# A change to a kernel

A Trainium2 kernel in raw Bass. Each change is traced through the code before it is run; then its result is given, and at the end why.

## The inputs

The reference program's inputs, by name, type and shape:

~~~text
dense_ctx: float32 [1024, 16]
ids: int32 [1024, 39]
tbl_0: float32 [12500, 16]
tbl_1: float32 [12500, 16]
tbl_2: float32 [125000, 16]
tbl_3: float32 [12500, 16]
tbl_4: float32 [1000, 16]
tbl_5: float32 [1250, 16]
tbl_6: float32 [1250, 16]
tbl_7: float32 [12500, 16]
tbl_8: float32 [1250, 16]
tbl_9: float32 [12500, 16]
tbl_10: float32 [125000, 16]
tbl_11: float32 [125000, 16]
tbl_12: float32 [12500, 16]
tbl_13: float32 [1000, 16]
tbl_14: float32 [125000, 16]
tbl_15: float32 [125000, 16]
tbl_16: float32 [125000, 16]
tbl_17: float32 [1000, 16]
tbl_18: float32 [125000, 16]
tbl_19: float32 [1250, 16]
tbl_20: float32 [1250, 16]
tbl_21: float32 [12500, 16]
tbl_22: float32 [1000, 16]
tbl_23: float32 [1000, 16]
tbl_24: float32 [1000, 16]
tbl_25: float32 [1000, 16]
tbl_26: float32 [12500, 16]
tbl_27: float32 [125000, 16]
tbl_28: float32 [1250, 16]
tbl_29: float32 [125000, 16]
tbl_30: float32 [1000, 16]
tbl_31: float32 [1250, 16]
tbl_32: float32 [1000, 16]
tbl_33: float32 [12500, 16]
tbl_34: float32 [12500, 16]
tbl_35: float32 [12500, 16]
tbl_36: float32 [1250, 16]
tbl_37: float32 [1250, 16]
tbl_38: float32 [125000, 16]
W_top1: float32 [400, 512]
b_top1: float32 [512]
W_top2: float32 [512, 256]
b_top2: float32 [256]
W_top3: float32 [256, 1]
L0_rec_f0: float32 [1521, 128]
L0_rec_f1: float32 [4992, 128]
L0_rec_f2: float32 [4992, 128]
~~~

## The kernel

This version passes the check below. Parts that the changes do not touch are left out, as marked.

~~~python
import concourse.bass as bass
from concourse import mybir
from contextlib import ExitStack
FP32 = mybir.dt.float32
F32R = mybir.dt.float32r
I32 = mybir.dt.int32
ALU = mybir.AluOpType
ACT = mybir.ActivationFunctionType
AX = mybir.AxisListType
B, F, D, H = 1024, 39, 16, 128
N1, N2, ND = 512, 256, 16
P = 128
BLK_B = P // D
TILE_B = 4 * BLK_B
QUADS = B // P
TILES, BLOCKS = 4, 16
COLS = 4 * P
REP = 3
FX = F + 1
SPARE = P - REP * F
PAIRK = 7
FULL = PAIRK - 1
WHOLE_SHIFTS = REP * FULL
END_FIELDS, END_SHIFTS = 10, 4
END = END_FIELDS * END_SHIFTS
LAST_ROWS = REP * END
X_AT = 320
X_LOADS, END_LOADS, PARTNER_LOADS, WIDE_STORES, DIAG_LOADS = REP + 1, REP, REP + 1 + REP, 2, BLK_B
PIECES = 10
A_PIECES = [0, 2, 4, 6, 8]
D_PIECES = [1, 3, 5, 7, 9]
D_OPS = sum(min(4, F - 4 * q) for q in D_PIECES)
PARTS = 4 * len(A_PIECES)
WARM_UP = 14
TREE = 3
BANKS = 4
S_PAIR = [3 + 4 * k for k in range(PAIRK)]
S_HIGH = [x + 1 for x in S_PAIR]
S_LOW = [x + 2 for x in S_PAIR]
S_SUM = [x + 7 for x in S_PAIR]
S_XBANK = 1
S_XEND = S_PAIR[FULL - 1] + 2
S_X = 17
G_LAG = 3
G_STEP = {10 * n + 32: (0, n) for n in range(4, BLOCKS - G_LAG)}
G_STEP.update({49: (0, 0), 53: (0, 1), 60: (0, 2), 64: (0, 3), 2: (1, 13), 12: (1, 14), 22: (1, 15)})
L3_STEP = 4
S_L3 = range(39, 39 + (F + L3_STEP - 1) // L3_STEP)
S_L3_COPY = 49
S_H1 = range(79, 79 + N1 // P)
S_RELU1 = range(83, 85)
S_H2 = range(119, 119 + N2 // P)
S_RELU2 = 122
S_Y = 159
Q_HALVE, Q_FINISH = 7, 8
LAST_HALVE, LAST_FINISH = [1, 7], [2, 8]
CURS = 3
FIELDS = 4
GATHERS = (F + FIELDS - 1) // FIELDS
WIDE = F + 20
def rows_of(k):
    return P if k < FULL else LAST_ROWS
def g_made(u, at):
    late = [s for s, (back, _) in G_STEP.items() if s < at and (back == 0 or u > 0)]
    return max(0, u * BLOCKS - G_LAG) + len(late)
def x_turned(u, at):
    return min(QUADS * TILES, u * TILES + 1 + len([i for i in range(TILES) if 4 * PIECES * i + S_X <= at]))
def cin_kernel(nc, t, out):
    ctx = ExitStack()
    with ctx:
        def sb(name, shape, dt=FP32):
            return ctx.enter_context(nc.sbuf_tensor(name, shape, dt))
        def bank(name):
            return ctx.enter_context(nc.psum_tensor(name, [P, 512], FP32))
        def sem(name):
            return ctx.enter_context(nc.semaphore(name))
# ... lines 77 to 95 left out
        x_end = [sb(f"x_end{i}", [LAST_ROWS, COLS]) for i in range(2)]
        partners = [sb(f"partners{i}", [P, PAIRK, COLS]) for i in range(2)]
# ... lines 98 to 104 left out
        x_diag = [sb(f"x_diag{i}", [P, 4, BLK_B, FX]) for i in range(2)]
        G = sb("G", [P, TILES, FX, TILE_B])
# ... lines 107 to 112 left out
        x_bank = bank("x_bank")
# ... lines 114 to 129 left out
        x_wide = t["x_wide"]
# ... lines 131 to 141 left out
        gathered = [sem(f"gathered{i}") for i in range(2)]
        rows_ready = sem("rows_ready")
        ones_set = sem("ones_set")
        x_rep_loaded = [sem(f"x_rep_loaded{i}") for i in range(2)]
        x_end_loaded = [sem(f"x_end_loaded{i}") for i in range(2)]
        transposed = sem("transposed")
        x_cols_ready = sem("x_cols_ready")
        x_bank_ready = sem("x_bank_ready")
        first_partners = sem("first_partners")
        rows_stored = sem("rows_stored")
        wide_stored = sem("wide_stored")
        partners_loaded = [sem(f"partners_loaded{i}") for i in range(2)]
        pairs_ready = sem("pairs_ready")
        pairs_hi_ready = sem("pairs_hi_ready")
        pairs_lo_ready = sem("pairs_lo_ready")
        pairs_used = sem("pairs_used")
        cur1_hi_ready = sem("cur1_hi_ready")
        cur1_lo_ready = sem("cur1_lo_ready")
        sum1_ready = sem("sum1_ready")
        l2d_ready = sem("l2d_ready")
        l2a_ready = sem("l2a_ready")
        acc_done = sem("acc_done")
        prod_done = sem("prod_done")
        tree_done = sem("tree_done")
        halved = sem("halved")
        cur2_ready = sem("cur2_ready")
        diag_cleared = sem("diag_cleared")
        x_diag_loaded = [sem(f"x_diag_loaded{i}") for i in range(2)]
        g_ready = sem("g_ready")
# ... lines 171 to 189 left out
        def wait(eng, s, value):
            if not isinstance(value, int) or value > 0:
                eng.wait_ge(s, value)
        def value(eng, v):
            if not isinstance(v, int):
                eng.compute_val(v)
            return v
        def over_quads(eng, quad):
            for u in range(QUADS):
                quad(u, u == 0, u == QUADS - 1)
        @block.sync
        def _(sp):
# ... lines 202 to 206 left out
            sp.dma_start(w0_swapped, t["w0_swapped"].rearrange("(k p) m -> p k m", p=P)).then_inc(w0_loaded, 16)
            for (part, cols), loaded in zip(w1_raw, w1_loaded):
                sp.dma_start(part, t["w1"][cols, :].rearrange("(f g) m -> g f m", g=H)).then_inc(loaded, 16)
            sp.dma_start(shift_rows, t["shift_rows"]).then_inc(const_loaded, 16)
            def store_tile(tile, i):
                gathers = value(sp, (tile - i % 2) * GATHERS * 8 + GATHERS * 16)
                flat = x_wide[bass.ds(tile, 1), :, :]
                src = emb[i % 2]
                sp.wait_ge(gathered[i % 2], gathers)
                whole = bass.AP(flat.tensor, flat.offset, [[D, P], [FIELDS * COLS, GATHERS], [1, D]])
                sp.dma_start(whole, src[:]).then_inc(rows_stored, 16)
                some = bass.AP(flat.tensor, flat.offset + (F + 1) * COLS, [[D, (FIELDS - 1) * TILE_B], [1, D]])
                sp.dma_start(some, src[TILE_B:P, 0, :]).then_inc(wide_stored, 16)
                more = bass.AP(flat.tensor, flat.offset + (F + FIELDS) * COLS, [[D, P], [FIELDS * COLS, 4], [1, D]])
                sp.dma_start(more, src[:, 1:5, :]).then_inc(wide_stored, 16)
            def load_x(tile, i):
                wait(sp, pairs_ready, (tile - 1) * PAIRK)
                wait(sp, x_cols_ready, tile - 1)
                sp.wait_ge(rows_stored, (tile + 1) * 16)
                first = x_wide[bass.ds(tile, 1), 0:F, :].rearrange("o r c -> (o r) c")
                for r in range(REP):
                    sp.dma_start(x_rep[i % 2][r * F:(r + 1) * F, :], first).then_inc(x_rep_loaded[i % 2], 16)
                sp.dma_start(x_rep[i % 2][REP * F:P, :], first[0:SPARE, :]).then_inc(x_rep_loaded[i % 2], 16)
                end = first[SPARE:SPARE + 1, :]
                src = bass.AP(end.tensor, end.offset, [[0, END_SHIFTS], [COLS, END_FIELDS], [1, COLS]])
                for r in range(REP):
                    sp.dma_start(x_end[i % 2][r * END:(r + 1) * END, :], src).then_inc(x_end_loaded[i % 2], 16)
                sp.wait_ge(wide_stored, (tile + 1) * WIDE_STORES * 16)
            def load_partners(tile, i):
                if tile == 2:
                    sp.wait_ge(pairs_lo_ready, PAIRK)
                flat = x_wide[bass.ds(tile, 1), :, :]
                for r in range(REP):
                    src = bass.AP(flat.tensor, flat.offset + r * COLS, [[COLS, F], [REP * COLS, FULL], [1, COLS]])
                    sp.dma_start(partners[i % 2][r * F:(r + 1) * F, 0:FULL, :], src
                                 ).then_inc(partners_loaded[i % 2], 16)
                src = bass.AP(flat.tensor, flat.offset + WHOLE_SHIFTS * COLS,
                              [[COLS, SPARE], [COLS, FULL], [1, COLS]])
                sp.dma_start(partners[i % 2][REP * F:P, 0:FULL, :], src).then_inc(partners_loaded[i % 2], 16)
                src = bass.AP(flat.tensor, flat.offset + (SPARE + WHOLE_SHIFTS) * COLS,
                              [[COLS, END_SHIFTS], [COLS, END_FIELDS], [1, COLS]])
                for r in range(REP):
                    sp.dma_start(partners[i % 2][r * END:(r + 1) * END, FULL, :], src
                                 ).then_inc(partners_loaded[i % 2], 16)
            def load_diag(tile, i):
                turned, used = value(sp, tile + 1), value(sp, (tile - 1) * 4)
                sp.wait_ge(x_cols_ready, turned)
                wait(sp, g_ready, used)
                for b in range(BLK_B):
                    at = slice(b * D, (b + 1) * D)
                    sp.dma_start(x_diag[i % 2][at, :, b, :], x_cols[i][at]).then_inc(x_diag_loaded[i % 2], 16)
            store_tile(0, 0)
            load_x(0, 0)
            store_tile(1, 1)
            load_x(1, 1)
            sp.wait_ge(w0_lo_ready, 1)
            load_partners(1, 1)
            sp.wait_ge(diag_cleared, 2)
            load_diag(0, 0)
            def quad(u, first, last):
                for i in range(TILES):
                    tile, ahead = u * TILES + i, not (last and i >= TILES - 2)
                    if ahead:
                        store_tile(tile + 2, (i + 2) % TILES)
                        load_x(tile + 2, (i + 2) % TILES)
                        load_partners(tile + 2, (i + 2) % TILES)
                    if not (last and i == TILES - 1):
                        load_diag(tile + 1, (i + 1) % TILES)
                    if first and i == 0:
                        load_top()
            def load_top():
                sp.dma_start(w2[:], t["w2"].rearrange("(f g) m -> g f m", g=H)).then_inc(top_loaded, 16)
                sp.dma_start(wt1[:], t["wt1"].rearrange("(k p) n -> p k n", p=P)).then_inc(top_loaded, 16)
                sp.dma_start(wt2[:], t["wt2"].rearrange("(k p) n -> p k n", p=P)).then_inc(top_loaded, 16)
                sp.dma_start(wt3[:], t["wt3"]).then_inc(top_loaded, 16)
                sp.dma_start(bt1[:], t["bt1"]).then_inc(top_loaded, 16)
                sp.dma_start(bt2[:], t["bt2"]).then_inc(top_loaded, 16)
                sp.dma_start(dense[:], t["dense"]).then_inc(top_loaded, 16)
# ... lines 285 to 289 left out
        def _(pool):
            def find_rows(tile, i):
                wait(pool, gathered[i % 2], value(pool, (tile - i % 2) * GATHERS * 8))
                wait(pool, rows_stored, (tile - 1) * 16)
                wait(pool, wide_stored, (tile - 1) * WIDE_STORES * 16)
                pool.tensor_tensor(rows[i % 2][:], ids[:, bass.ds(tile, 1), :].rearrange("p o j -> p (o j)"),
                                   first_row[:], ALU.add).then_inc(rows_ready, 1)
                pool.wait_ge(rows_ready, value(pool, tile + 1))
            def gather(tile, i, j):
                pool.indirect_dma_start(
                    emb[i % 2][:, j, :], None, t["table"],
                    bass.IndirectOffsetOnAxis(ap=rows[i % 2][:, j:j + 1], axis=0)).then_inc(gathered[i % 2], 16)
            def add_parts(u, n):
                g, v, out4 = u * BLOCKS + n, parts[n % 2], tails[n % 2]
                pool.wait_ge(prod_done, (g + 1) * len(A_PIECES))
                pool.wait_ge(acc_done, (g + 1) * D_OPS)
                pool.tensor_tensor(v[:, 0:8], v[:, 0:8], v[:, 8:16], ALU.add).then_inc(tree_done, 1)
                pool.wait_ge(tree_done, g * TREE + 1)
                pool.tensor_tensor(v[:, 0:4], v[:, 0:4], v[:, 4:8], ALU.add).then_inc(tree_done, 1)
                wait(pool, cur2_ready, g - 1)
                pool.wait_ge(tree_done, g * TREE + 2)
                pool.tensor_tensor(out4[:], v[:, 0:4], v[:, 16:20], ALU.add).then_inc(tree_done, 1)
            def add_last_parts():
                g, v = QUADS * BLOCKS - 1, parts[(BLOCKS - 1) % 2]
                pool.wait_ge(prod_done, g * len(A_PIECES) + 3)
                pool.tensor_tensor(v[:, 4:8], v[:, 4:8], v[:, 8:12], ALU.add).then_inc(tree_done, 1)
                pool.wait_ge(prod_done, g * len(A_PIECES) + 4)
                pool.wait_ge(tree_done, g * TREE + 1)
                pool.tensor_tensor(v[:, 4:8], v[:, 4:8], v[:, 12:16], ALU.add).then_inc(tree_done, 1)
            for i in range(TILES):
                pool.memset(x_cols[i][:, :, F:FX], 1.0).then_inc(ones_set, 1)
            pool.wait_ge(ids_loaded, 16)
            pool.wait_ge(first_row_loaded, 16)
            for tile in range(2):
                find_rows(tile, tile)
                for j in range(GATHERS):
                    gather(tile, tile, j)
            for i in range(2):
                pool.memset(x_diag[i][:], 0.0).then_inc(diag_cleared, 1)
            find_rows(2, 2)
            for j in range(GATHERS):
                gather(2, 2, j)
            find_rows(3, 3)
            def quad(u, first, last):
                for n in range(BLOCKS):
                    i, k = n // 4, n % 4
                    tile = u * TILES + i + 3
                    if not (last and i >= 1):
                        for j in range(GATHERS * k // 4, GATHERS * (k + 1) // 4):
                            gather(tile, i + 3, j)
                    if k == 3 and not last:
                        find_rows(tile + 1, i + 4)
                    if last and n == BLOCKS - 1:
                        add_last_parts()
                    else:
                        add_parts(u, n)
            over_quads(pool, quad)
        @block.scalar
        def _(act):
            def weigh_piece(u, n, q):
                g, i = u * BLOCKS + n, A_PIECES.index(q)
                k = g * len(A_PIECES) + i
                if i == 0:
                    wait(act, tree_done, (g - 1) * TREE)
                    act.wait_ge(x_cols_ready, u * TILES + n // 4 + 1)
                act.wait_ge(l2a_ready, k + 1)
                src = pieces[(n * PIECES + q) % BANKS]
                for r in range(4):
                    f = 4 * q + r
                    last = nc.scalar.activation(parts[n % 2][:, 4 * i + r, :], src[:, r * H:(r + 1) * H], ACT.Copy,
                                                scale=x_cols[n // 4][:, n % 4, f:f + 1])
                last.then_inc(prod_done, 1)
            def copy_x_cols(tile, i):
                act.wait_ge(transposed, tile + 1)
                wait(act, acc_done, (tile - 3) * 4 * D_OPS)
                if i >= 2:
                    wait(act, x_diag_loaded[i % 2], (tile - i) // 2 * 16 * DIAG_LOADS)
                else:
                    wait(act, x_diag_loaded[i % 2], (tile - i - 2) // 2 * 16 * DIAG_LOADS)
                src = gx_bank[:, X_AT:X_AT + 4 * F].rearrange("p (j f) -> p j f", f=F)
                nc.scalar.activation(x_cols[i][:, :, 0:F], src, ACT.Copy).then_inc(x_cols_ready, 1)
            def copy_x_rep(tile, i):
                act.wait_ge(x_rep_loaded[i % 2], (tile - i % 2) * 8 * X_LOADS + 16 * X_LOADS)
                act.wait_ge(pairs_ready, tile * PAIRK)
                nc.scalar.activation(x_bank[:], x_rep[i % 2][:], ACT.Copy).then_inc(x_bank_ready, 1)
            def copy_x_end(tile, i):
                act.wait_ge(x_end_loaded[i % 2], (tile - i % 2) * 8 * END_LOADS + 16 * END_LOADS)
                act.wait_ge(pairs_ready, tile * PAIRK + FULL)
                nc.scalar.activation(x_bank[0:LAST_ROWS, :], x_end[i % 2][:], ACT.Copy).then_inc(x_bank_ready, 1)
            def take_pairs_high(tile, i, k):
                g, buf, rows = tile * PAIRK + k, (i * PAIRK + k) % 2, rows_of(k)
                act.wait_ge(pairs_ready, g + 1)
                wait(act, pairs_used, g - 1)
                src = first_pairs[0:rows, k, :] if tile == 0 else pairs[0:rows, :]
                nc.scalar.activation(pairs_hi[buf][0:rows, :], src, ACT.Copy).then_inc(pairs_hi_ready, 1)
            def copy_cur1_hi(tile, i):
                act.wait_ge(pairs_used, (tile + 1) * PAIRK)
                wait(act, l2d_ready, (tile - 1) * 4 * len(D_PIECES))
                nc.scalar.activation(cur1_hi[i % 2][:], cur1_bank[:], ACT.Copy).then_inc(cur1_hi_ready, 1)
            def copy_g(u, n):
                g = u * BLOCKS + n
                act.wait_ge(g_ready, g + 1)
                if n == 0:
                    wait(act, l3_copied, u)
                dst = G[:, n // 4, :, (n % 4) * BLK_B:(n % 4 + 1) * BLK_B]
                nc.scalar.activation(dst, gx_bank[:, 0:FX * BLK_B].rearrange("p (b f) -> p f b", f=FX),
                                     ACT.Copy).then_inc(g_copied, 1)
            def copy_l3(u):
                act.wait_ge(l3_ready, u + 1)
                wait(act, y_ready, u)
                nc.scalar.activation(sum2.rearrange("p (t b) -> p t b", b=TILE_B), G[:, :, F, :], ACT.Copy)
                nc.scalar.activation(sum3, cur1_bank[:, 0:P], ACT.Copy).then_inc(l3_copied, 1)
            def relu1(u, half, sums=h_sums):
                act.wait_ge(top_loaded, 7 * 16)
                act.wait_ge(h1_ready, u + 1)
                wait(act, h2_ready, u)
                for m in range(half * N1 // P // 2, (half + 1) * N1 // P // 2):
                    last = nc.scalar.activation(h1[:, m, :], sums[m], ACT.Relu,
                                                bias=bt1[:, m:m + 1])
                last.then_inc(h1_copied, 1)
            def relu2(u, sums=h_sums):
                act.wait_ge(h2_ready, u + 1)
                act.wait_ge(h1_ready, u + 1)
                for m in range(N2 // P):
                    last = nc.scalar.activation(h2[:, m, :], sums[m], ACT.Relu,
                                                bias=bt2[:, m:m + 1])
                last.then_inc(h2_copied, 1)
            def copy_y(u):
                act.wait_ge(y_ready, u + 1)
                nc.scalar.activation(sum1[0:1, bass.ds(u * P, P)], cur1_bank[0:1, 0:P], ACT.Copy).then_inc(y_copied, 1)
            act.wait_ge(w0_summed, 1)
            nc.scalar.activation(w0_hi[:, 0:FULL, :], w0_raw[:, 0:FULL, :], ACT.Copy)
            nc.scalar.activation(w0_lo[:, FULL, :], w0_raw[:, FULL, :], ACT.Copy).then_inc(w0_hi_ready, 1)
            for (part, cols), loaded in zip(w1_raw, w1_loaded):
                act.wait_ge(loaded, 16)
                nc.scalar.activation(w1_hi[:, cols], part.rearrange("p f m -> p (f m)"), ACT.Copy
                                     ).then_inc(w1_hi_ready, 1)
            act.wait_ge(ones_set, TILES)
            copy_x_cols(0, 0)
            for k in range(PAIRK):
                take_pairs_high(0, 0, k)
            copy_cur1_hi(0, 0)
            act.wait_ge(w1_lo_ready, 2)
            def quad(u, first, last):
                for i in range(TILES):
                    tile, more = u * TILES + i, not (last and i == TILES - 1)
                    for s in range(4 * PIECES):
                        n, q = 4 * i + s // PIECES, s % PIECES
                        if q in A_PIECES:
                            weigh_piece(u, n, q)
                        at = 4 * PIECES * i + s
                        if more and s == S_XBANK:
                            copy_x_rep(tile + 1, i + 1)
                        if more and s == S_XEND:
                            copy_x_end(tile + 1, i + 1)
                        if more and s in S_HIGH:
                            take_pairs_high(tile + 1, i + 1, S_HIGH.index(s))
                        if more and s == S_X + 1:
                            copy_x_cols(tile + 1, (i + 1) % TILES)
                        if at - 1 in G_STEP:
                            back, b = G_STEP[at - 1]
                            if u >= back:
                                copy_g(u - back, b)
                        if not first:
                            if at == S_L3_COPY:
                                copy_l3(u - 1)
                            if at in S_RELU1:
                                relu1(u - 1, S_RELU1.index(at))
                            if at == S_RELU2:
                                relu2(u - 1)
                            if at == S_Y:
                                copy_y(u - 1)
                        if more and s == S_SUM[-1] + 1:
                            copy_cur1_hi(tile + 1, i + 1)
            over_quads(act, quad)
            u = QUADS - 1
            for n in range(BLOCKS - G_LAG, BLOCKS):
                copy_g(u, n)
            act.wait_ge(g_copied, QUADS * BLOCKS)
            act.wait_ge(y_ready, u)
            nc.scalar.activation(sum2.rearrange("p (t b) -> p t b", b=TILE_B), G[:, :, F, :], ACT.Copy
                                 ).then_inc(sum2_last, 1)
            act.wait_ge(l3_ready, u + 1)
            nc.scalar.activation(sum3, cur1_bank[:, 0:P], ACT.Copy).then_inc(l3_copied, 1)
            for m in (0, 2):
# ... lines 475 to 481 left out
        def _(dve):
            def sum_piece(u, n, q):
                g, i = u * BLOCKS + n, D_PIECES.index(q)
                if i == 0:
                    dve.wait_ge(prod_done, g * len(A_PIECES) + 1)
                dve.wait_ge(l2d_ready, g * len(D_PIECES) + i + 1)
                src = pieces[(n * PIECES + q) % BANKS]
                for r in range(min(4, F - 4 * q)):
                    f, e = 4 * q + r, 4 * i + r
                    acc = parts[n % 2][:, r, :]
                    if i > 0 and r % 2 == 0:
                        dve.wait_ge(acc_done, g * D_OPS + min(e - 2, D_OPS))
                    nc.vector.scalar_tensor_tensor(acc, src[:, r * H:(r + 1) * H], x_cols[n // 4][:, n % 4, f:f + 1],
                                                   acc, ALU.mult, ALU.add).then_inc(acc_done, 1)
            def make_pairs(tile, i, k):
                g, rows = tile * PAIRK + k, rows_of(k)
                if k in (0, FULL):
                    dve.wait_ge(x_bank_ready, 2 * tile - (1 if k == 0 else 0))
                if k == 0:
                    dve.wait_ge(partners_loaded[i % 2],
                                (tile - i % 2) * 8 * PARTNER_LOADS + i % 2 * 16 * PARTNER_LOADS)
                dve.wait_ge(pairs_lo_ready, g)
                nc.vector.tensor_tensor(pairs[0:rows, :], partners[i % 2][0:rows, k, :], x_bank[0:rows, :],
                                        ALU.mult).then_inc(pairs_ready, 1)
            def make_first_pairs(k):
                rows = rows_of(k)
                dve.wait_ge(x_rep_loaded[0], 16 * X_LOADS)
                dve.wait_ge(first_partners, k + 1)
                if k == FULL:
                    dve.wait_ge(x_end_loaded[0], 16 * END_LOADS)
                x = x_rep[0] if k < FULL else x_end[0]
                nc.vector.tensor_tensor(first_pairs[0:rows, k, :], first_banks[k][0:rows, :], x[0:rows, :],
                                        ALU.mult).then_inc(pairs_ready, 1)
            def take_pairs_low(tile, i, k):
                g, buf, rows = tile * PAIRK + k, (i * PAIRK + k) % 2, rows_of(k)
                dve.wait_ge(pairs_hi_ready, g + 1)
                wait(dve, pairs_used, g - 1)
                src = first_pairs[0:rows, k, :] if tile == 0 else pairs[0:rows, :]
                if k < FULL:
                    nc.vector.tensor_tensor(pairs_lo[buf][0:rows, :], src,
                                            pairs_hi[buf][0:rows, :].bitcast(FP32), ALU.subtract
                                            ).then_inc(pairs_lo_ready, 1)
                else:
                    nc.vector.scalar_tensor_tensor(pairs_lo[buf][0:rows, :], pairs_hi[buf][0:rows, :].bitcast(FP32),
                                                   take_low[0:rows, 0:1], src, ALU.mult, ALU.add
                                                   ).then_inc(pairs_lo_ready, 1)
            def take_cur1(tile, col, i):
                dve.wait_ge(cur1_hi_ready, tile + 1)
                nc.vector.tensor_tensor(cur1_lo[i % 2][:], cur1_bank[:], cur1_hi[i % 2][:].bitcast(FP32),
                                        ALU.subtract).then_inc(cur1_lo_ready, 1)
                nc.vector.tensor_reduce(sum1[:, bass.ds(col, TILE_B)],
                                        cur1_bank[:].rearrange("p (b d) -> p b d", d=D), AX.X, ALU.add
                                        ).then_inc(sum1_ready, 1)
            def add_last_parts():
                g, v, out4 = QUADS * BLOCKS - 1, parts[(BLOCKS - 1) % 2], tails[(BLOCKS - 1) % 2]
                dve.wait_ge(prod_done, (g + 1) * len(A_PIECES))
                dve.wait_ge(acc_done, (g + 1) * D_OPS)
                nc.vector.tensor_tensor(v[:, 0:4], v[:, 0:4], v[:, 16:20], ALU.add).then_inc(last_added, 1)
                dve.wait_ge(cur2_ready, g - 1)
                dve.wait_ge(tree_done, g * TREE + 2)
                dve.wait_ge(last_added, 1)
                nc.vector.tensor_tensor(out4[:], v[:, 0:4], v[:, 4:8], ALU.add).then_inc(tree_done, 1)
            def halve_tails(u, n):
                g, v = u * BLOCKS + n, tails[n % 2]
                dve.wait_ge(tree_done, (g + 1) * TREE)
                nc.vector.tensor_tensor(v[:, 0:2], v[:, 0:2], v[:, 2:4], ALU.add).then_inc(halved, 1)
            def finish_cur2(u, n):
                g, v = u * BLOCKS + n, tails[n % 2]
                wait(dve, g_ready, g - CURS + 1)
                dve.wait_ge(halved, g + 1)
                nc.vector.tensor_tensor(cur2[g % CURS][:], v[:, 0], v[:, 1], ALU.add).then_inc(cur2_ready, 1)
            dve.wait_ge(w0_loaded, 2 * 16)
            nc.vector.tensor_tensor(w0_raw, w0_raw, w0_swapped, ALU.add).then_inc(w0_summed, 1)
            dve.wait_ge(const_loaded, 3 * 16)
            dve.wait_ge(w0_hi_ready, 1)
            nc.vector.tensor_tensor(w0_lo[:, 0:FULL, :], w0_raw[:, 0:FULL, :], w0_hi[:, 0:FULL, :].bitcast(FP32),
                                    ALU.subtract)
            nc.vector.scalar_tensor_tensor(w0_hi[:, FULL, :], w0_lo[:, FULL, :].bitcast(FP32), take_low[:, 1:2],
                                           w0_raw[:, FULL, :], ALU.mult, ALU.add).then_inc(w0_lo_ready, 1)
            for n, (part, cols) in enumerate(w1_raw):
                dve.wait_ge(w1_hi_ready, n + 1)
                nc.vector.tensor_tensor(w1_lo[:, cols], part.rearrange("p f m -> p (f m)"),
                                        w1_hi[:, cols].bitcast(FP32), ALU.subtract).then_inc(w1_lo_ready, 1)
            make_first_pairs(0)
            for k in range(1, PAIRK):
                make_first_pairs(k)
                take_pairs_low(0, 0, k - 1)
            take_pairs_low(0, 0, PAIRK - 1)
            take_cur1(0, 0, 0)
            def quad(u, first, last):
                for i in range(TILES):
                    tile, more = u * TILES + i, not (last and i == TILES - 1)
                    for s in range(4 * PIECES):
                        n, q = 4 * i + s // PIECES, s % PIECES
                        if q in D_PIECES:
                            sum_piece(u, n, q)
                        if last and n == BLOCKS - 1:
                            if q in LAST_HALVE:
                                halve_tails(u, n - 2 + LAST_HALVE.index(q))
                            if q in LAST_FINISH:
                                finish_cur2(u, n - 2 + LAST_FINISH.index(q))
                        elif q in (Q_HALVE, Q_FINISH):
                            step = halve_tails if q == Q_HALVE else finish_cur2
                            if n >= 2:
                                step(u, n - 2)
                            elif not first:
                                step(u - 1, BLOCKS + n - 2)
                        if more and s in S_PAIR:
                            make_pairs(tile + 1, i + 1, S_PAIR.index(s))
                        if more and s in S_LOW:
                            take_pairs_low(tile + 1, i + 1, S_LOW.index(s))
                        if more and s == S_SUM[-1] + 2:
                            take_cur1(tile + 1, (tile + 1) * TILE_B, i + 1)
            over_quads(dve, quad)
            add_last_parts()
            halve_tails(QUADS - 1, BLOCKS - 1)
            finish_cur2(QUADS - 1, BLOCKS - 1)
            dve.wait_ge(top_loaded, 7 * 16)
            dve.wait_ge(h2_ready, QUADS - 1)
            for m in (1, 3):
                dve.wait_ge(h1_last_ready, m + 1)
                nc.vector.tensor_scalar(h1[:, m, :], h1_last[m], bt1[:, m:m + 1], 0.0, ALU.add, ALU.max
                                        ).then_inc(h1_last_dve, 1)
            dve.wait_ge(h2_last_ready, 2)
            nc.vector.tensor_scalar(h2[:, 1, :], h2_last[1], bt2[:, 1:2], 0.0, ALU.add, ALU.max
                                    ).then_inc(h2_last_dve, 1)
        @block.tensor
        def _(pe):
            def transpose_x(tile, i, gs):
                pe.wait_ge(x_rep_loaded[i % 2], (tile - i % 2) * 8 * X_LOADS + 16 * X_LOADS)
                wait(pe, x_cols_ready, tile)
                wait(pe, g_copied, gs)
                for j in range(4):
                    last = nc.tensor.transpose(x_turns[j], x_rep[i % 2][0:F, j * P:(j + 1) * P], ident[0:F, 0:F])
                last.then_inc(transposed, 1)
            def shift_first(k):
                if k == 0:
                    pe.wait_ge(x_rep_loaded[0], 16 * X_LOADS)
                if first_banks[k] is gx_bank:
                    pe.wait_ge(x_cols_ready, 1)
                nc.tensor.matmul(first_banks[k][0:rows_of(k), :], shift_rows[:, k, 0:rows_of(k)],
                                 x_rep[0][:], start=True, stop=True).then_inc(first_partners, 1)
            def sum_pairs(tile, i, k):
                g, buf, rows = tile * PAIRK + k, (i * PAIRK + k) % 2, rows_of(k)
                pe.wait_ge(pairs_lo_ready, g + 1)
                if k == 0:
                    wait(pe, cur1_lo_ready, tile)
                    wait(pe, sum1_ready, tile)
                    if i == 1:
                        wait(pe, y_copied, tile // TILES - 1)
                    if i == 2:
                        wait(pe, l3_copied, tile // TILES)
                    if i == 3:
                        wait(pe, h1_copied, tile // TILES * 2)
                    if i == TILES:
                        wait(pe, h2_copied, tile // TILES - 1)
                hi, lo = pairs_hi[buf][0:rows, :], pairs_lo[buf][0:rows, :]
                if k < FULL:
                    nc.tensor.matmul(cur1_bank[:], w0_hi[0:rows, k, :], hi, start=k == 0, stop=False)
                    nc.tensor.matmul(cur1_bank[:], w0_lo[0:rows, k, :], hi, start=False, stop=False)
                nc.tensor.matmul(cur1_bank[:], w0_hi[0:rows, k, :], lo, start=False, stop=k == PAIRK - 1
                                 ).then_inc(pairs_used, 1)
            def layer2_piece(u, n, q):
                width = min(4, F - 4 * q) * H
                dst = pieces[(n * PIECES + q) % BANKS]
                g, back = (u * BLOCKS + n, q - BANKS) if q >= BANKS else (u * BLOCKS + n - 1, q - BANKS + PIECES)
                if back in D_PIECES:
                    wait(pe, acc_done, g * D_OPS + min(4 * (D_PIECES.index(back) + 1), D_OPS))
                else:
                    wait(pe, prod_done, g * len(A_PIECES) + A_PIECES.index(back) + 1)
                lo, hi = cur1_lo[n // 4 % 2], cur1_hi[n // 4 % 2]
                cols = slice(n % 4 * P, (n % 4 + 1) * P)
                ws = slice(4 * q * H, 4 * q * H + width)
                nc.tensor.matmul(dst[:, 0:width], hi[:, cols], w1_hi[:, ws], start=True, stop=False)
                nc.tensor.matmul(dst[:, 0:width], hi[:, cols], w1_lo[:, ws], start=False, stop=False)
                nc.tensor.matmul(dst[:, 0:width], lo[:, cols], w1_hi[:, ws], start=False, stop=True
                                 ).then_inc(l2d_ready if q in D_PIECES else l2a_ready, 1)
            def make_g(u, n, turned=QUADS * TILES):
                g = u * BLOCKS + n
                pe.wait_ge(cur2_ready, g + 1)
                pe.wait_ge(x_cols_ready, turned)
                if n % 4 == 0:
                    tile = u * TILES + n // 4
                    pe.wait_ge(x_diag_loaded[n // 4 % 2], (tile - n // 4 % 2) * 8 * DIAG_LOADS + 16 * DIAG_LOADS)
                wait(pe, g_copied, g)
                nc.tensor.matmul(gx_bank[:, 0:FX * BLK_B], cur2[g % CURS][:],
                                 x_diag[n // 4 % 2][:, n % 4].rearrange("p b f -> p (b f)"),
                                 start=True, stop=True).then_inc(g_ready, 1)
            def layer3(u, step, tiles):
                if step == 0:
                    pe.wait_ge(top_loaded, 7 * 16)
                    pe.wait_ge(g_copied, (u + 1) * BLOCKS)
                    pe.wait_ge(cur1_lo_ready, tiles)
                    pe.wait_ge(sum1_ready, tiles)
                for f in range(step * L3_STEP, min(F, (step + 1) * L3_STEP)):
                    last = nc.tensor.matmul(cur1_bank[:, 0:P], w2[:, f, :], G[:, :, f, :], start=f == 0, stop=f == F - 1)
                if step == len(S_L3) - 1:
                    last.then_inc(l3_ready, 1)
            def top1_early(u, m, sums, tiles=QUADS * TILES):
                dst, ms = sums[m], slice(m * P, (m + 1) * P)
                if m == 0:
                    pe.wait_ge(cur1_lo_ready, tiles)
                    pe.wait_ge(sum1_ready, tiles)
                nc.tensor.matmul(dst, wt1[:, 0, ms], sum1[:, bass.ds(u * P, P)], start=True, stop=False)
                nc.tensor.matmul(dst, wt1[:, 3, ms], dense[:, bass.ds(u * P, P)], start=False, stop=False)
            def top1_late(u, m, sums):
                dst, ms = sums[m], slice(m * P, (m + 1) * P)
                nc.tensor.matmul(dst, wt1[:, 1, ms], sum2, start=False, stop=False)
                last = nc.tensor.matmul(dst, wt1[:, 2, ms], sum3, start=False, stop=True)
                if m == N1 // P - 1:
                    last.then_inc(h1_ready, 1)
            def top2(u, m, sums=h_sums, tiles=QUADS * TILES):
                pe.wait_ge(h1_copied, (u + 1) * 2)
                pe.wait_ge(cur1_lo_ready, tiles)
                pe.wait_ge(sum1_ready, tiles)
                for k in range(N1 // P):
                    last = nc.tensor.matmul(sums[m], wt2[:, k, m * P:(m + 1) * P], h1[:, k, :],
                                            start=k == 0, stop=k == N1 // P - 1)
                if m == N2 // P - 1:
                    last.then_inc(h2_ready, 1)
            def top3(u, tiles=QUADS * TILES):
                pe.wait_ge(h2_copied, u + 1)
                pe.wait_ge(cur1_lo_ready, tiles)
                pe.wait_ge(sum1_ready, tiles)
                for k in range(N2 // P):
                    last = nc.tensor.matmul(cur1_bank[0:1, 0:P], wt3[:, k:k + 1], h2[:, k, :], start=k == 0,
                                            stop=k == N2 // P - 1)
                last.then_inc(y_ready, 1)
            def warm_up(count, bank):
                for _ in range(count):
                    nc.tensor.matmul(bank[:], w1_hi[:, 0:P], w1_hi[:, 0:512], start=True, stop=True)
            pe.wait_ge(w1_hi_ready, 1)
            pe.wait_ge(gathered[0], GATHERS * 16)
            warm_up(WARM_UP, pieces[0])
            pe.wait_ge(const_loaded, 3 * 16)
# ... lines 717 to 721 left out
            pe.wait_ge(w0_lo_ready, 1)
            for k in range(PAIRK):
                sum_pairs(0, 0, k)
            pe.wait_ge(w1_hi_ready, 2)
            pe.wait_ge(w1_lo_ready, 2)
            warm_up(6, pieces[3])
            def quad(u, first, last):
                for i in range(TILES):
                    tile, more = u * TILES + i, not (last and i == TILES - 1)
                    pe.wait_ge(cur1_hi_ready, tile + 1)
                    pe.wait_ge(cur1_lo_ready, tile + 1)
                    for s in range(4 * PIECES):
                        n, q = 4 * i + s // PIECES, s % PIECES
                        at = 4 * PIECES * i + s
                        layer2_piece(u, n, q)
                        if more and s == S_X:
                            transpose_x(tile + 1, (i + 1) % TILES, g_made(u, at))
                        if more and s in S_SUM:
                            sum_pairs(tile + 1, i + 1, S_SUM.index(s))
                        if at in G_STEP:
                            back, b = G_STEP[at]
                            if u >= back:
                                make_g(u - back, b, x_turned(u, at))
                        if not first:
                            if at in S_L3:
                                layer3(u - 1, S_L3.index(at), u * TILES + 2)
                            if at in S_H1:
                                if at == S_H1[0]:
                                    pe.wait_ge(l3_copied, u)
                                top1_early(u - 1, S_H1.index(at), h_sums, u * TILES + 3)
                                top1_late(u - 1, S_H1.index(at), h_sums)
                            if at in S_H2:
                                top2(u - 1, S_H2.index(at), h_sums, u * TILES + 4)
                            if at == S_Y:
                                top3(u - 1, min(u * TILES + 5, QUADS * TILES))
# ... lines 757 to 792 left out
def kernel(**inputs):
# ... lines 794 to 806 left out
    first, swapped, seen = np.zeros((PAIRK, P, H), w0.dtype), np.zeros((PAIRK, P, H), w0.dtype), {}
# ... lines 808 to 831 left out
    def by_partition(v):
        return np.ascontiguousarray(np.asarray(v).reshape(-1, P).T)
# ... lines 834 to 845 left out
    t = {k: nc.dram_tensor(f"in_{k}", v.shape, mybir.dt.from_np(v.dtype), kind="ExternalInput").ap()
         for k, v in arrays.items()}
    t["x_wide"] = nc.dram_tensor("x_wide", (B // TILE_B, WIDE, COLS), FP32, kind="Internal").ap()
    out = nc.dram_tensor("out", (1, B), FP32, kind="ExternalOutput").ap()
# ... lines 850 to 853 left out
~~~

## The check

Each version is built for the chip and then run in the instruction-level simulator with its race detector on. The run must end, and the outputs must be finite and agree with the reference within bounds. A version can fail by a data race, a semaphore race, a deadlock, NaN or inf, wrong values, a read of memory that it has not written, or a refusal by the build. The simulator fills memory that was never written with NaN and refuses most reads of bytes that still belong to an earlier tile. The race detector takes semaphore waits and drains, with what follows from them, as order. Queue order serves between TensorE's matmuls and transposes, except in the row-tile case below; on another engine it does not order a compute instruction's write after an earlier compute instruction's read, whatever the distance. It also counts as data races, when nothing orders them, two engines on one PSUM bank and 32-partition quadrant, reads included; two matmuls from different row tiles of one tiling mode into one bank and quadrant; and two Pool instructions in which different Q7 cores both read or both write the same 16 partitions, the cores being counted from each operand's start partition. A wait on an engine's compute instruction covers its earlier compute instructions. Most reads of SBUF or PSUM bytes last written under another tensor's name are refused, padding included.

## Change 1, to the kernel above

~~~diff
--- before.py
+++ after.py
@@ -25,7 +25,8 @@
 END = END_FIELDS * END_SHIFTS
 LAST_ROWS = REP * END
 X_AT = 320
-X_LOADS, END_LOADS, PARTNER_LOADS, WIDE_STORES, DIAG_LOADS = REP + 1, REP, REP + 1 + REP, 2, BLK_B
+X_LOADS, END_LOADS, WIDE_STORES, DIAG_LOADS = REP + 1, REP, 2, BLK_B
+PARTNER_LOADS, LATE_LOADS = REP + 1, REP + 1 + REP
 PIECES = 10
 A_PIECES = [0, 2, 4, 6, 8]
 D_PIECES = [1, 3, 5, 7, 9]
@@ -34,13 +35,19 @@
 WARM_UP = 14
 TREE = 3
 BANKS = 4
-S_PAIR = [3 + 4 * k for k in range(PAIRK)]
-S_HIGH = [x + 1 for x in S_PAIR]
-S_LOW = [x + 2 for x in S_PAIR]
-S_SUM = [x + 7 for x in S_PAIR]
-S_XBANK = 1
-S_XEND = S_PAIR[FULL - 1] + 2
+class Steps:
+    def __init__(self, begin, lag):
+        self.pair = [begin + 4 * k for k in range(PAIRK)]
+        self.high = [x + 1 for x in self.pair]
+        self.low = [x + 2 for x in self.pair]
+        self.sum = [x + lag for x in self.pair]
+        self.x_bank = begin - 2
+        self.x_end = self.pair[FULL - 1] + 2
+        self.cur1 = self.sum[-1] + 1
+LATE = PAIRK // 2
+S_USUAL, S_BEGIN = Steps(3, 7), Steps(8, 5)
 S_X = 17
+FIRST_OF_TWO = 9
 G_LAG = 3
 G_STEP = {10 * n + 32: (0, n) for n in range(4, BLOCKS - G_LAG)}
 G_STEP.update({49: (0, 0), 53: (0, 1), 60: (0, 2), 64: (0, 3), 2: (1, 13), 12: (1, 14), 22: (1, 15)})
@@ -151,6 +158,7 @@
         rows_stored = sem("rows_stored")
         wide_stored = sem("wide_stored")
         partners_loaded = [sem(f"partners_loaded{i}") for i in range(2)]
+        partners_late = [sem(f"partners_late{i}") for i in range(2)]
         pairs_ready = sem("pairs_ready")
         pairs_hi_ready = sem("pairs_hi_ready")
         pairs_lo_ready = sem("pairs_lo_ready")
@@ -227,27 +235,33 @@
                 for r in range(REP):
                     sp.dma_start(x_rep[i % 2][r * F:(r + 1) * F, :], first).then_inc(x_rep_loaded[i % 2], 16)
                 sp.dma_start(x_rep[i % 2][REP * F:P, :], first[0:SPARE, :]).then_inc(x_rep_loaded[i % 2], 16)
+            def load_end(tile, i):
+                first = x_wide[bass.ds(tile, 1), 0:F, :].rearrange("o r c -> (o r) c")
                 end = first[SPARE:SPARE + 1, :]
                 src = bass.AP(end.tensor, end.offset, [[0, END_SHIFTS], [COLS, END_FIELDS], [1, COLS]])
                 for r in range(REP):
                     sp.dma_start(x_end[i % 2][r * END:(r + 1) * END, :], src).then_inc(x_end_loaded[i % 2], 16)
+            def load_partners(tile, i, a, b, loaded):
+                if tile == 2 and a == 0:
+                    sp.wait_ge(pairs_lo_ready, PAIRK)
                 sp.wait_ge(wide_stored, (tile + 1) * WIDE_STORES * 16)
-            def load_partners(tile, i):
-                if tile == 2:
-                    sp.wait_ge(pairs_lo_ready, PAIRK)
                 flat = x_wide[bass.ds(tile, 1), :, :]
                 for r in range(REP):
-                    src = bass.AP(flat.tensor, flat.offset + r * COLS, [[COLS, F], [REP * COLS, FULL], [1, COLS]])
-                    sp.dma_start(partners[i % 2][r * F:(r + 1) * F, 0:FULL, :], src
-                                 ).then_inc(partners_loaded[i % 2], 16)
-                src = bass.AP(flat.tensor, flat.offset + WHOLE_SHIFTS * COLS,
-                              [[COLS, SPARE], [COLS, FULL], [1, COLS]])
-                sp.dma_start(partners[i % 2][REP * F:P, 0:FULL, :], src).then_inc(partners_loaded[i % 2], 16)
+                    src = bass.AP(flat.tensor, flat.offset + (r + a * REP) * COLS,
+                                  [[COLS, F], [REP * COLS, b - a], [1, COLS]])
+                    sp.dma_start(partners[i % 2][r * F:(r + 1) * F, a:b, :], src).then_inc(loaded[i % 2], 16)
+                src = bass.AP(flat.tensor, flat.offset + (WHOLE_SHIFTS + a) * COLS,
+                              [[COLS, SPARE], [COLS, b - a], [1, COLS]])
+                sp.dma_start(partners[i % 2][REP * F:P, a:b, :], src).then_inc(loaded[i % 2], 16)
+            def load_late(tile, i):
+                load_end(tile, i)
+                load_partners(tile, i, LATE, FULL, partners_late)
+                flat = x_wide[bass.ds(tile, 1), :, :]
                 src = bass.AP(flat.tensor, flat.offset + (SPARE + WHOLE_SHIFTS) * COLS,
                               [[COLS, END_SHIFTS], [COLS, END_FIELDS], [1, COLS]])
                 for r in range(REP):
                     sp.dma_start(partners[i % 2][r * END:(r + 1) * END, FULL, :], src
-                                 ).then_inc(partners_loaded[i % 2], 16)
+                                 ).then_inc(partners_late[i % 2], 16)
             def load_diag(tile, i):
                 turned, used = value(sp, tile + 1), value(sp, (tile - 1) * 4)
                 sp.wait_ge(x_cols_ready, turned)
@@ -257,19 +271,24 @@
                     sp.dma_start(x_diag[i % 2][at, :, b, :], x_cols[i][at]).then_inc(x_diag_loaded[i % 2], 16)
             store_tile(0, 0)
             load_x(0, 0)
+            load_end(0, 0)
+            sp.wait_ge(wide_stored, WIDE_STORES * 16)
             store_tile(1, 1)
             load_x(1, 1)
             sp.wait_ge(w0_lo_ready, 1)
-            load_partners(1, 1)
-            sp.wait_ge(diag_cleared, 2)
-            load_diag(0, 0)
+            load_partners(1, 1, 0, LATE, partners_loaded)
+            load_late(1, 1)
             def quad(u, first, last):
                 for i in range(TILES):
                     tile, ahead = u * TILES + i, not (last and i >= TILES - 2)
                     if ahead:
                         store_tile(tile + 2, (i + 2) % TILES)
                         load_x(tile + 2, (i + 2) % TILES)
-                        load_partners(tile + 2, (i + 2) % TILES)
+                        load_partners(tile + 2, (i + 2) % TILES, 0, LATE, partners_loaded)
+                        load_late(tile + 2, (i + 2) % TILES)
+                    if first and i == 0:
+                        sp.wait_ge(diag_cleared, 2)
+                        load_diag(0, 0)
                     if not (last and i == TILES - 1):
                         load_diag(tile + 1, (i + 1) % TILES)
                     if first and i == 0:
@@ -324,16 +343,20 @@
                 find_rows(tile, tile)
                 for j in range(GATHERS):
                     gather(tile, tile, j)
-            for i in range(2):
-                pool.memset(x_diag[i][:], 0.0).then_inc(diag_cleared, 1)
             find_rows(2, 2)
-            for j in range(GATHERS):
+            for j in range(FIRST_OF_TWO):
                 gather(2, 2, j)
-            find_rows(3, 3)
             def quad(u, first, last):
                 for n in range(BLOCKS):
                     i, k = n // 4, n % 4
                     tile = u * TILES + i + 3
+                    if first and n == 0:
+                        add_parts(u, n)
+                        for j in range(FIRST_OF_TWO, GATHERS):
+                            gather(2, 2, j)
+                        find_rows(3, 3)
+                    if first and n in (1, 2):
+                        pool.memset(x_diag[n - 1][:], 0.0).then_inc(diag_cleared, 1)
                     if not (last and i >= 1):
                         for j in range(GATHERS * k // 4, GATHERS * (k + 1) // 4):
                             gather(tile, i + 3, j)
@@ -341,7 +364,7 @@
                         find_rows(tile + 1, i + 4)
                     if last and n == BLOCKS - 1:
                         add_last_parts()
-                    else:
+                    elif not (first and n == 0):
                         add_parts(u, n)
             over_quads(pool, quad)
         @block.scalar
@@ -438,12 +461,13 @@
                         if q in A_PIECES:
                             weigh_piece(u, n, q)
                         at = 4 * PIECES * i + s
-                        if more and s == S_XBANK:
+                        steps = S_BEGIN if first and i == 0 else S_USUAL
+                        if more and s == steps.x_bank:
                             copy_x_rep(tile + 1, i + 1)
-                        if more and s == S_XEND:
+                        if more and s == steps.x_end:
                             copy_x_end(tile + 1, i + 1)
-                        if more and s in S_HIGH:
-                            take_pairs_high(tile + 1, i + 1, S_HIGH.index(s))
+                        if more and s in steps.high:
+                            take_pairs_high(tile + 1, i + 1, steps.high.index(s))
                         if more and s == S_X + 1:
                             copy_x_cols(tile + 1, (i + 1) % TILES)
                         if at - 1 in G_STEP:
@@ -459,7 +483,7 @@
                                 relu2(u - 1)
                             if at == S_Y:
                                 copy_y(u - 1)
-                        if more and s == S_SUM[-1] + 1:
+                        if more and s == steps.cur1:
                             copy_cur1_hi(tile + 1, i + 1)
             over_quads(act, quad)
             u = QUADS - 1
@@ -498,8 +522,9 @@
                 if k in (0, FULL):
                     dve.wait_ge(x_bank_ready, 2 * tile - (1 if k == 0 else 0))
                 if k == 0:
-                    dve.wait_ge(partners_loaded[i % 2],
-                                (tile - i % 2) * 8 * PARTNER_LOADS + i % 2 * 16 * PARTNER_LOADS)
+                    dve.wait_ge(partners_loaded[i % 2], (tile + i % 2) * 8 * PARTNER_LOADS)
+                if k == LATE:
+                    dve.wait_ge(partners_late[i % 2], (tile + i % 2) * 8 * LATE_LOADS)
                 dve.wait_ge(pairs_lo_ready, g)
                 nc.vector.tensor_tensor(pairs[0:rows, :], partners[i % 2][0:rows, k, :], x_bank[0:rows, :],
                                         ALU.mult).then_inc(pairs_ready, 1)
@@ -586,11 +611,12 @@
                                 step(u, n - 2)
                             elif not first:
                                 step(u - 1, BLOCKS + n - 2)
-                        if more and s in S_PAIR:
-                            make_pairs(tile + 1, i + 1, S_PAIR.index(s))
-                        if more and s in S_LOW:
-                            take_pairs_low(tile + 1, i + 1, S_LOW.index(s))
-                        if more and s == S_SUM[-1] + 2:
+                        steps = S_BEGIN if first and i == 0 else S_USUAL
+                        if more and s in steps.pair:
+                            make_pairs(tile + 1, i + 1, steps.pair.index(s))
+                        if more and s in steps.low:
+                            take_pairs_low(tile + 1, i + 1, steps.low.index(s))
+                        if more and s == steps.cur1 + 1:
                             take_cur1(tile + 1, (tile + 1) * TILE_B, i + 1)
             over_quads(dve, quad)
             add_last_parts()
@@ -736,8 +762,9 @@
                         layer2_piece(u, n, q)
                         if more and s == S_X:
                             transpose_x(tile + 1, (i + 1) % TILES, g_made(u, at))
-                        if more and s in S_SUM:
-                            sum_pairs(tile + 1, i + 1, S_SUM.index(s))
+                        steps = S_BEGIN if first and i == 0 else S_USUAL
+                        if more and s in steps.sum:
+                            sum_pairs(tile + 1, i + 1, steps.sum.index(s))
                         if at in G_STEP:
                             back, b = G_STEP[at]
                             if u >= back:
~~~

### Trace

1. Hunks in order.
 - Constants: `PARTNER_LOADS` becomes 4, `LATE_LOADS` is 7, and a `Steps` class gives `S_USUAL` and `S_BEGIN`. `LATE` = 3, `FIRST_OF_TWO` = 9.
 - Semaphores: two `partners_late` are added.
 - SP loads: `load_x` loses the x_end loads and the `wide_stored` wait. `load_end`, a split `load_partners` and `load_late` are new.
 - SP sequence: a `wide_stored` wait is added for tile 0, and `load_diag(0, 0)` moves into the first quad trip.
 - Pool: the `x_diag` memsets, the tenth gather of tile 2 and `find_rows(3, 3)` move into quad 0, with `add_parts(0, 0)` moved ahead.
 - ACT, DVE and PE: the step tables are chosen per tile, and a `partners_late` wait is added at `k == LATE`.

2. Step tables. `Steps(3, 7)` gives pair 3..27, high 4..28, low 5..29, sum 10..34, x_bank 1, x_end 25 and cur1 35, so `take_cur1` is at 36. These equal the old constants. `Steps(8, 5)` gives pair 8,12,..,32, high 9..33, low 10..34, sum 13..37, x_bank 6, x_end 30 and cur1 38, with `take_cur1` at 39. All lie below 40, so no call is dropped. All three engines choose by `first and i == 0`, so they agree.

3. Can the shorter lag of 5 block? PE at step s needs the DVE low of s-3 and the ACT high of s-4. At s=37 it needs `pairs_lo_ready` 14, which DVE makes at s=34. By then DVE and ACT need only pieces up to 34, which PE has issued. `take_pairs_high` k waits `pairs_used` g-1, thus sum k-2 at pair_k - 3, and the high is at pair_k + 1. ACT's `copy_cur1_hi` at 38 waits `pairs_used` 14, which PE posts at 37. PE then waits for `cur1_hi_ready` and `cur1_lo_ready` 2 before tile 1, with DVE at 39. No cycle appears.

4. Could x_bank be overwritten while read? `copy_x_rep(1)` waits `pairs_ready` 7 at step 6. `copy_x_end` at 30 waits `pairs_ready` 13, i.e. pair 5 made at DVE step 28. Pair 6 at 32 waits `x_bank_ready` 2. The bank changes hands only across waits, and ACT reads `pairs`, not x_bank, in between.

5. Partner counts. The first part makes 3 + 1 = 4 DMAs, so 64 per tile. `(tile + i % 2) * 8 * PARTNER_LOADS` gives 64 for tile 1 on index 1, 64 for tile 2 on index 0 (tile 0 loads none), 128 for tiles 3 and 4, and so on. The late part makes 4 + 3 = 7, so 112: tile 1 waits 2*56 = 112, tile 2 waits 112, tile 3 waits 224. The waits name full totals, as the Trainium skill's DMA page demands when it says only the full count means that all data landed. Could the next load of that parity fill a count? `load_x(tile)` first waits `pairs_ready` (tile-1)*7, so pairs k=0 and k=3 of tile-2 have already met their waits. The semaphore question closes there.

6. Addresses. `(r + a * REP) * COLS` with step `REP * COLS` and count b-a gives shift r+3k for k in a..b-1. The spare rows get `WHOLE_SHIFTS + a` onward. The largest row is 38+2+15 = 55, or 10+18+5 = 33 for spare rows, below WIDE = 59. Shapes [39,3,512] match the destination `a:b`. Columns 0..2, 3..5 and 6 are all written before their readers: k=0..2 after `partners_loaded`, k=3..6 after `partners_late`.

7. Waits removed from `load_x`. `wide_stored` for tile 0 is kept before `store_tile(1)`. For tile 1 and later `load_partners` waits `(tile + 1) * WIDE_STORES * 16` before any wide row is read and before the next store. Pool's `find_rows(3, 3)` wait of 64 cannot be met by tile 2's stores, since SP waited for 64 first. x_end reads only field rows 11..20, covered by `rows_stored`.

8. Is x_end or partners overwritten too early? `load_end(2)` follows `load_x(2)`, which waits `pairs_ready` 7; pair 6 of tile 0 read `x_end[0]`. For tile 3 the wait of 14 implies that pair 6 of tile 1 ran, and that pair waited `x_bank_ready` 2, so ACT's copy is over. `partners[0]` for tile 2 also has the `pairs_lo_ready` wait under `a == 0`; the late call comes after it on SP. The declaration of first_pairs is left out, but every load into `partners[0]` remains behind that wait.

9. Pool sequence. After nine gathers of tile 2, quad 0 n=0 runs `add_parts(0, 0)`: `prod_done` 5, `acc_done` 19. Does block 0 need anything that SP does after `store_tile(2)`? SP stops there at `gathered[0]` 320, which needs the tenth gather. Before that SP has issued tile 1's x_rep, x_end and both partner parts, which is all that tile 0's steps use. Block 0 reaches only x_bank, pair 0 and high 0 of tile 1. Thus Pool proceeds, the gather follows, and `gathered[0]` reaches 320. The remaining gather still uses `rows[0]`, since `find_rows(3, 3)` writes `rows[1]`, and `find_rows(4, 4)` waits 320.

10. Remaining gathers. `find_rows(3, 3)` waits `gathered[1]` 160, `rows_stored` 32 and `wide_stored` 64, all from tile 1. Tile 3's gathers 0..1 come after it in n=0, 2..4 in n=1, and 5..6 and 7..9 after. `elif not (first and n == 0)` avoids a second `add_parts`; n=1 then follows with `tree_done` 4. Counts stay three per block.

11. x_diag. Memsets come at n=1 and n=2, before the `add_parts` of each. Who loads first? `load_diag(0, 0)` waits `diag_cleared` 2, and `load_diag(1, 1)` follows it on SP, so neither is wiped. Pool reaches n=2 once block 1 (steps to 19) is done; PE asks for `x_diag_loaded[0]` 128 only in `make_g(0, 0)` at step 49. SP reaches the load after tile 2's stores and loads, needing `pairs_ready` 7, `x_cols_ready` 1 and `pairs_lo_ready` 7, all early. `load_diag(1)` needs `x_cols_ready` 2, from ACT at step 18. No loop of waits forms.

12. Is x_cols[0] overwritten before the later diag load? `copy_x_cols(4, 0)` waits `x_diag_loaded[0]` (4-2)//2*128 = 128, tile 0's total. `load_diag(2)` waits `g_ready` 4, so tile 0's `make_g` calls have finished with `x_diag[0]` and with that count. For later find_rows: `find_rows(4, 4)` at n=3 waits `rows_stored` 48 from `store_tile(2)`, and `find_rows(5)` at n=7 waits 64 from `store_tile(3)`, which SP reaches after load_diag(1) and load_top. Those depend on steps up to 18 and on Pool's n=2, both earlier.

13. Last quad: `ahead` stops loads at tile 31, and waits for tiles 30 and 31 keep the formulas of step 5. `first` and `last` never coincide with 8 quads. Lines left out could name the removed constants; none of the printed ones does. No operand changes engine or memory, and no buffer grows.

14. The riskiest access is the load into `x_diag` after the moved memsets, with the SP stall on tile 2's last gather. `sp.wait_ge(diag_cleared, 2)` orders the bytes, and block 0's independence of later SP work excludes the cycle. Nothing found fails, so a pass is expected.

Verdict before the run: it passes the check (chance of passing: 88 in 100).

### Result

The version passed the check. It also gave the right result on a Trainium2 chip.

## Why change 1 passed

A near version failed with a semaphore race:

~~~text
SemaphoreRace: SP (I-75) increments semaphore 125:wide_stored from 32 to 48 and is not ordered after Pool (I-1314)'s wait for it >= 32, which can be met by SP (I-63) (incremented it to 16), SP (I-64) (incremented it to 32) and also by SP (I-64) (incremented it to 32) and this update: on hardware the wait may pass after either.
~~~

From that version to this one:

~~~diff
--- before.py
+++ after.py
@@ -273,4 +273,5 @@
             load_x(0, 0)
             load_end(0, 0)
+            sp.wait_ge(wide_stored, WIDE_STORES * 16)
             store_tile(1, 1)
             load_x(1, 1)
~~~

The most fragile place is `wide_stored` around tile 0. Each `store_tile` adds two increments of 16. Pool's `find_rows(2, 2)` waits for `(tile - 1) * WIDE_STORES * 16` = 32, meaning both wide stores of tile 0, before the gathers overwrite `emb[0]`.

In the earlier kernel, `load_x(0, 0)` ended in `sp.wait_ge(wide_stored, (tile + 1) * WIDE_STORES * 16)`, so SP waited for 32 before `store_tile(1, 1)`. The change moves that wait into `load_partners`, which is never called for tile 0. The added `sp.wait_ge(wide_stored, WIDE_STORES * 16)` restores it.

The near version lacks only that line. Its message has SP I-63 and I-64 bring the count to 32, and I-75 bring it to 48. These are likely tile 0's two stores and tile 1's first; Pool's I-1314 is likely in `find_rows(2, 2)`. With no SP wait on `wide_stored` between them, I-75's update can help meet the wait.

The rule is in the message. The Trainium skill's DMA page gives the chip side: two DMAs in flight on one semaphore can fill a count before the earlier one has landed. From tile 1 on, `load_partners` waits for the full total before the next `store_tile`.

The trace in hindsight. Step 7 decided it: it listed the wait removed from `load_x`, saw that tile 0 keeps one "before `store_tile(1)`", and argued that a later tile's stores cannot meet an earlier wait. It worked this out for `find_rows(3, 3)` at 64 and left unnamed the wait of 32 in `find_rows(2, 2)`, which the near version likely broke; the same reasoning covers it.

The pass settles for the simulator the doubts over the stall on tile 2's tenth gather (step 9) and the moved `x_diag` memsets (step 11); the chip run gave the right result. Step 8 noted that the declaration of `first_pairs` is left out, and step 13 noted that left-out lines could use removed constants.

To carry over. When a wait moves out of a per-tile load helper into one that some tiles never call, check for each skipped tile that the issuing engine still waits for the full DMA count, or is ordered after the other engine's wait for it, before it issues the next DMA on that semaphore, if another engine waits for that count.
